# A change to a kernel

A Trainium2 kernel in Tile for eight cores. Each change is traced through the code before it is run; then its result is given, and at the end why.

## The inputs

From the reference program:

~~~python
kernel_name = 'mk_adj_ffn_d2_adj_r2_130863'
~~~

The reference program's inputs, by name, type and shape, before any split over the cores:

~~~text
x: bfloat16 [128, 128, 128]
adj: bfloat16 [128, 128, 128]
L0_gnn_W_w: bfloat16 [128, 128]
L0_gnn_W_b: bfloat16 [128]
L0_gnn_a_w: bfloat16 [256]
L0_gnn_a_b: bfloat16 [1]
L0_ffn_ln_w: bfloat16 [128]
L0_ffn_ln_b: bfloat16 [128]
L0_ffn_W: bfloat16 [128, 128]
L0_ffn_b: bfloat16 [128]
L1_gnn_weight: bfloat16 [256, 128]
L1_gnn_bias: bfloat16 [128]
L1_ffn_Wr: bfloat16 [128, 8]
L1_ffn_br: bfloat16 [8]
L1_ffn_ln_g: bfloat16 [8, 128]
L1_ffn_ln_b: bfloat16 [8, 128]
L1_ffn_W1: bfloat16 [8, 128, 512]
L1_ffn_b1: bfloat16 [8, 512]
L1_ffn_W2: bfloat16 [8, 512, 128]
L1_ffn_b2: bfloat16 [8, 128]
~~~

## The kernel

This version passes the check below. Lines that stand in the diff are not repeated here, as marked.

~~~python
from concourse import mybir
from concourse.masks import make_identity
F32 = mybir.dt.float32
F16 = mybir.dt.float16
BF = mybir.dt.bfloat16
A = mybir.AluOpType
F = mybir.ActivationFunctionType
ET = mybir.EngineType
X_AX = mybir.AxisListType.X
NG = 16
GPG = 4
NGRP = NG // GPG
T = GPG * 128
PC = 2 * GPG
N_IT = 30
EPS = 1e-5
PERIOD = 5820
SCHED = (
    {"mm": 763, "tanh": 1227, "acc": 1854, "silu": 2346, "s1": 3316, "sq": 2973, "msq": 3995, "s2": 3458, "v": 4198, "pow": 4400, "tr": 5563, "sn": 6035, "bias": 4407},
    {"mm": 2424, "tanh": 2887, "acc": 3600, "silu": 4064, "s1": 4691, "sq": 4691, "msq": 5239, "s2": 5155, "v": 5494, "pow": 5696, "tr": 6850, "sn": 7513, "bias": 5297},
    {"mm": 3050, "tanh": 3513, "acc": 4140, "silu": 4604, "s1": 5830, "sq": 5571, "msq": 6169, "s2": 6240, "v": 6579, "pow": 6781, "tr": 7940, "sn": 8404, "bias": 8510},
    {"mm": 4848, "tanh": 5346, "acc": 5973, "silu": 6437, "s1": 7116, "sq": 7064, "msq": 7529, "s2": 7528, "v": 7895, "pow": 8097, "tr": 9687, "sn": 10151, "bias": 7258},
)
def input_shard_spec():
    return {
        "x": (("core_a", "core_b", "hbm"), None, None),
        "adj": (("core_a", "core_b", "hbm"), None, None),
    }
def kernel(tc, ins, outs):
    nc = tc.nc
    out = outs[0]
    with (
        tc.sbuf_pool(name="const", bufs=1) as cp,
        tc.sbuf_pool(name="big", bufs=1) as bp,
        tc.sbuf_pool(name="work", bufs=6) as wp,
        tc.sbuf_pool(name="small", bufs=8) as sp,
        tc.psum_pool(name="pr", bufs=2) as pr,
    ):
        py_cm = tc.psum_pool(name="py", bufs=1)
        py = py_cm.__enter__()
# ... lines 41 to 46 stand in the diff
            t = cp.tile(shape, BF, name="l_" + name)
            eng.dma_start(out=t[:], in_=ap)
            return t
        for g in range(NGRP):
            gs = slice(g * GPG, (g + 1) * GPG)
            nc.sync.dma_start(out=xb[:, gs, :], in_=ins["x"][gs, :, :].rearrange("g n d -> n g d"))
            nc.sync.dma_start(out=ab[:, gs, :], in_=ins["adj"][gs, :, :].rearrange("g n d -> n g d"))
        q = nc.scalar
# ... lines 55 to 60 stand in the diff
        fb = load(q, "fb", [128, 1], ins["L0_ffn_b"][:].rearrange("(p o) -> p o", o=1))
        q = nc.sync
        lng = load(q, "lng", [128, 8], ins["L1_ffn_ln_g"][:, :].rearrange("e d -> d e"))
        lnb = load(q, "lnb", [128, 8], ins["L1_ffn_ln_b"][:, :].rearrange("e d -> d e"))
        w1 = load(q, "w1", [128, 8, 512], ins["L1_ffn_W1"][:, :, :].rearrange("e d h -> d e h"))
        b1r = load(q, "b1r", [1, 8 * 512], ins["L1_ffn_b1"][:, :].flatten().rearrange("(o p) -> o p", o=1))
        gw = load(q, "gw", [128, 2, 128], ins["L1_gnn_weight"][:, :].rearrange("(k d) f -> d k f", k=2))
        wr = load(q, "wr", [128, 8], ins["L1_ffn_Wr"][:, :])
        br_bc = load(q, "br", [128, 8], ins["L1_ffn_br"][:].partition_broadcast(128))
        w2 = load(q, "w2", [128, 8, 4, 128], ins["L1_ffn_W2"][:, :, :].rearrange("e (c h) d -> h e c d", c=4))
        gbrow = cp.tile([128, 128], BF, name="gbrow")
        nc.gpsimd.memset(gbrow[:], 0.0)
        q.dma_start(out=gbrow[0:1, :], in_=ins["L1_gnn_bias"][:].rearrange("(o p) -> o p", o=1))
        b2sel = cp.tile([PC * 8, PC, 128], BF, name="b2sel")
# ... lines 75 to 82 stand in the diff
        nc.vector.tensor_copy(idh[:], id32[:])
        id001 = cp.tile([128, 128], F16, name="id001")
        nc.vector.tensor_scalar(id001[:], id32[:], 0.01, None, A.mult)
        cmh = cp.tile([128, 128], F16, name="cmh")
        nc.vector.tensor_scalar(cmh[:], id32[:], -1.0 / 128, None, A.add)
        def const(name, shape, dt, val):
            t = cp.tile(shape, dt, name=name)
            nc.gpsimd.memset(t[:], val)
            return t
        meanh = const("meanh", [128, 1], F16, 1.0 / 128)
        meanb = const("meanb", [128, 1], BF, 1.0 / 128)
        mhalf = const("mhalf", [128, PC], F32, -0.5)
        onesh = const("onesh", [128, T], F16, 1.0)
        onesb = const("onesb", [1, 128], BF, 1.0 / 128)
        Y = [py.tile([128, T], F32, name="Y%d" % g) for g in range(NGRP)]
        def centre_free(src, name):
            m = cp.tile([128, 1], F32, name=name + "m")
            nc.vector.tensor_reduce(m[:], src, X_AX, A.add)
            nc.vector.tensor_scalar(m[:], m[:], -1.0 / 128, None, A.mult)
# ... lines 102 to 124 stand in the diff
            nc.vector.tensor_tensor(fbias[:], fbias[:], fb[:], A.add)
            p = pr.tile([128, T], F32, name="PR")
            nc.tensor.matmul(p[:, 0:128], wlc[:], id32[:], start=True, stop=True)
            nc.tensor.matmul(p[0:1, 128:256], fbias[:], id32[:], start=True, stop=True)
            nc.scalar.copy(ffn_w[:], p[:, 0:128])
            nc.scalar.copy(fbrow[0:1, :], p[0:1, 128:256])
        gnn_w = cp.tile([128, 256], F16, name="gnn_w")
        wrh = cp.tile([128, 8], F16, name="wrh")
        def prep_gnn():
            p = pr.tile([128, T], F32, name="PR")
            nc.tensor.matmul(p[:, 0:256], cmh[:], gw[:].rearrange("p k f -> p (k f)"), start=True, stop=True)
            nc.tensor.matmul(p[:, 256:264], cmh[:], wr[:], start=True, stop=True)
            nc.scalar.copy(gnn_w[:], p[:, 0:256])
            nc.scalar.copy(wrh[:], p[:, 256:264])
        w1h = cp.tile([128, 8, 512], F16, name="w1h")
        lsub = cp.tile([128, 8], F32, name="lsub")
        lngf = cp.tile([128, 8], F32, name="lngf")
        me = cp.tile([128, 8, 128], F16, name="me")
        def prep_me():
# ... lines 144 to 151 stand in the diff
            nc.tensor.matmul(p[:], onesb[:], b1r[:, e * 512:(e + 1) * 512], start=False, stop=True)
            evac(e, w1h[:, e, :], p[:])
        def evac(which, dst, src):
            if which % 2 == 0:
                nc.scalar.copy(dst, src)
            else:
                nc.vector.tensor_copy(dst, src)
        def pow_half(v, dtype, n=GPG):
            r = sp.tile([128, n], dtype, name="rs%d" % n + str(dtype))
            nc.gpsimd.tensor_tensor(r[:], v, mhalf[:, 0:n], A.pow)
            return r
        def chunk(ap, c):
            return ap[:, c * 128:(c + 1) * 128]
        def comb(ap, j):
            return ap.rearrange("p (i j) -> p j i", j=GPG)[:, j, :]
        def bcast(r16):
            rb = pr.tile([128, T], F16, name="PR")
            for c in range(GPG):
                nc.tensor.transpose(chunk(rb[:], c), r16[:, c:c + 1].to_broadcast([128, 128]), idh[:])
            return rb
        def scale(sT, rb):
            sn = wp.tile([128, T], F16, name="sn")
            nc.vector.tensor_tensor(sn[:], sT, rb[:], A.mult)
# ... lines 175 to 286 stand in the diff
        def f_mm(g, it):
            nc.tensor.matmul(Y[g][:, :], cmh[:] if it == 0 else ffn_w[:], sn_of[g][:], start=(it == 0), stop=True)
        def f_tanh(g, it):
            st = st_of[g] = {}
            st["t"] = wp.tile([128, T], F16, name="t")
            nc.scalar.activation(st["t"][:], Y[g][:, :], F.Tanh)
        def f_acc(g, it):
            nc.tensor.matmul(Y[g][:, :], id001[:], st_of[g]["t"][:], start=False, stop=True, skip_group_check=True)
        def f_silu(g, it):
            s = st_of[g]["s"] = wp.tile([128, T], F16, name="s")
            nc.scalar.activation(s[:], Y[g][:, :], F.Silu)
        def f_s1(g, it):
            s = st_of[g]["s"]
            q = st_of[g]["q1"] = pq.tile([128, 128], F32, name="Q1")
            for c in range(GPG):
                nc.tensor.matmul(q[:, c:c + 1], chunk(s, c), meanh[:], start=True, stop=True)
        def f_msq(g, it):
            m = st_of[g]["msq"] = sp.tile([128, GPG], F32, name="msq")
            nc.scalar.activation(m[:], st_of[g]["q1"][:, 0:GPG], F.Square)
        def f_sq(g, it):
            s = st_of[g]["s"]
            q = st_of[g]["sq"] = wp.tile([128, T], BF, name="sq")
            nc.vector.tensor_tensor(q[:], s[:], s[:], A.mult)
        def f_s2(g, it):
            sq = st_of[g]["sq"]
            q = st_of[g]["q2"] = pq.tile([128, 128], F32, name="Q2")
            for c in range(GPG):
                nc.tensor.matmul(q[:, c:c + 1], chunk(sq, c), meanb[:], start=True, stop=True)
        def f_v(g, it):
            st = st_of[g]
            v = st["v"] = sp.tile([128, GPG], F32, name="v")
            nc.vector.scalar_tensor_tensor(v[:], st["q2"][:, 0:GPG], EPS, st["msq"][:], op0=A.add, op1=A.subtract)
        def f_pow(g, it):
            st_of[g]["r"] = pow_half(st_of[g]["v"][:], F16)
        def f_tr(g, it):
            st_of[g]["rb"] = bcast(st_of[g]["r"])
        def f_sn(g, it):
# ... lines 324 to 468 stand in the diff
        ph = ph_cm.__enter__()
        hs_of = {}
        every = [bp.tile([128, 8, T], BF, name="every%d" % g) for g in range(NGRP)]
        outv = out[:, :, :].rearrange("a n d -> (a n d)").rearrange("(r g p f) -> g p r f", r=8, g=NGRP, p=128)
        def up(g, e):
            hs_of[(g, e)] = []
            for k in range(2):
                hp = ph.tile([128, 2, T], F32, name="hp")
                for j in range(2):
                    hc = 2 * k + j
                    nc.tensor.matmul(hp[:, j, :], w1h[:, e, hc * 128:(hc + 1) * 128], xc_of[g][:], start=True, stop=True)
                h = wp.tile([128, 2, T], F16, name="h")
                nc.scalar.activation(h[:], hp[:], F.Gelu)
                hs_of[(g, e)].append(h)
        def down(g, e):
            hs = hs_of.pop((g, e))
            if e == 0:
                residual(g)
            yp = pr.tile([128, GPG, 128], F32, name="PR")
            for j in range(GPG):
                for hc in range(4):
                    nc.tensor.matmul(yp[:, j, :], chunk(hs[hc // 2][:, hc % 2, :], j), w2[:, e, hc, :], start=(hc == 0), stop=(hc == 3))
            dst = X
            if e == 7:
                dst = bp.tile([128, GPG, 128], BF, name="mine%d" % g)
            for j in range(GPG):
                k = g * GPG + j
                nc.vector.scalar_tensor_tensor(dst[:, j if e == 7 else k, :], yp[:, j, :], gate_of[g // 2][:, (g % 2) * GPG + j, e:e + 1], X[:, k, :], op0=A.mult, op1=A.add)
            return dst
        def send(g, mine):
            with tc.collective(replica_groups=[list(range(8))], shared_outs=[every[g][:]], sems=1) as cc:
                (recv,) = cc.sems
                cc.remote_dma_broadcast_einops(every[g][:], mine[:].rearrange("p j d -> p (j d)"), remote_sem=recv, repeat="R p f -> S p R f")
                cc.wait_inc(recv, 16, acquire=[every[g][:]])
            nc.sync.dma_start(out=outv[g], in_=every[g][:])
# ... lines 504 to 511 stand in the diff
                dst = down(*u)
                if u[1] == 7:
                    send(u[0], dst)
        ph_cm.__exit__(None, None, None)
~~~

## The check

Each version is built for the chip and then run in the instruction-level simulator with its race detector on. The run must end, and the outputs must be finite and agree with the reference within bounds. A version can fail by a data race, a semaphore race, a deadlock, NaN or inf, wrong values, a read of memory that it has not written, or a refusal by the build. The simulator fills memory that was never written with NaN and refuses most reads of bytes that still belong to an earlier tile. Tile gives a tile its slot at its first write; tiles of one tag take their slots in the order in which the code first writes them, while other ready work may be reordered; a deadlock over slots is found when the kernel is built.

## Change 1, to the kernel above

~~~diff
--- before.py
+++ after.py
@@ -41,6 +41,8 @@
         pq_cm = tc.psum_pool(name="pq", bufs=1)
         pq = pq_cm.__enter__()
         everything = {ET.PE, ET.Activation, ET.DVE, ET.Pool}
+        id32 = cp.tile([128, 128], F32, name="id32")
+        make_identity(nc, id32[:])
         xb = bp.tile([128, NG, 128], BF, name="xb")
         ab = bp.tile([128, NG, 128], BF, name="ab")
         def load(eng, name, shape, ap):
@@ -55,6 +57,7 @@
         ww = load(q, "ww", [128, 128], ins["L0_gnn_W_w"][:, :])
         a2 = load(q, "a2", [128, 1], ins["L0_gnn_a_w"][128:256].rearrange("(p o) -> p o", o=1))
         wb = load(q, "wb", [128, 1], ins["L0_gnn_W_b"][:].rearrange("(p o) -> p o", o=1))
+        q = nc.sync
         fw = load(q, "fw", [128, 128], ins["L0_ffn_W"][:, :])
         flw = load(q, "flw", [128, 128], ins["L0_ffn_ln_w"][:].partition_broadcast(128))
         flb = load(q, "flb", [128, 128], ins["L0_ffn_ln_b"][:].partition_broadcast(128))
@@ -75,8 +78,6 @@
         nc.gpsimd.memset(b2sel[:], 0.0)
         for c in range(PC):
             q.dma_start(out=b2sel[8 * c:8 * c + 8, c, :], in_=ins["L1_ffn_b2"][:, :])
-        id32 = cp.tile([128, 128], F32, name="id32")
-        make_identity(nc, id32[:])
         idb = cp.tile([128, 128], BF, name="idb")
         nc.vector.tensor_copy(idb[:], id32[:])
         idh = cp.tile([128, 128], F16, name="idh")
@@ -102,23 +103,24 @@
             o = cp.tile([128, 128], F32, name=name)
             nc.vector.tensor_scalar(o[:], src, m[:, 0:1], None, A.add)
             return o
-        wc = centre_free(ww[:], "wc")
-        a2f = cp.tile([128, 1], F32, name="a2f")
-        nc.vector.tensor_copy(a2f[:], a2[:])
-        nc.tensor.matmul(Y[0][:, 0:128], wc[:], id32[:], start=True, stop=True)
-        nc.tensor.matmul(Y[0][:, 128:129], wc[:], a2f[:], start=True, stop=True)
         gat_w = cp.tile([128, 129], F16, name="gat_w")
-        nc.vector.tensor_copy(gat_w[:], Y[0][:, 0:129])
         wbf = cp.tile([128, 1], F32, name="wbf")
-        nc.vector.tensor_copy(wbf[:], wb[:])
+        def prep_gat():
+            wc = centre_free(ww[:], "wc")
+            a2f = cp.tile([128, 1], F32, name="a2f")
+            nc.vector.tensor_copy(a2f[:], a2[:])
+            nc.vector.tensor_copy(wbf[:], wb[:])
+            nc.tensor.matmul(Y[3][:, 0:128], wc[:], id32[:], start=True, stop=True)
+            nc.tensor.matmul(Y[3][:, 128:129], wc[:], a2f[:], start=True, stop=True)
+            nc.vector.tensor_copy(gat_w[:], Y[3][:, 0:129])
         ffn_w = cp.tile([128, 128], F16, name="ffn_w")
         fbrow = cp.tile([128, 128], F16, name="fbrow")
         nc.gpsimd.memset(fbrow[:], 0.0)
-        wl = cp.tile([128, 128], F32, name="wl")
-        nc.gpsimd.tensor_tensor(wl[:], fw[:], flw[:], A.mult)
-        wlb = cp.tile([128, 128], F32, name="wlb")
-        nc.gpsimd.tensor_tensor(wlb[:], fw[:], flb[:], A.mult)
         def prep_ffn():
+            wl = cp.tile([128, 128], F32, name="wl")
+            nc.gpsimd.tensor_tensor(wl[:], fw[:], flw[:], A.mult)
+            wlb = cp.tile([128, 128], F32, name="wlb")
+            nc.gpsimd.tensor_tensor(wlb[:], fw[:], flb[:], A.mult)
             wlc = centre_free(wl[:], "wlc")
             fbias = cp.tile([128, 1], F32, name="fbias")
             nc.vector.tensor_reduce(fbias[:], wlb[:], X_AX, A.add)
@@ -144,8 +146,8 @@
             nc.gpsimd.tensor_copy(lngf[:], lng[:])
             nc.gpsimd.tensor_tensor(lsub[:], lnb[:], lng[:], A.subtract)
             nc.gpsimd.tensor_scalar(lsub[:], lsub[:], 1.0 / 128, None, A.mult)
-            for e in range(8):
-                nc.gpsimd.tensor_scalar(me[:, e, :], id32[:], lngf[:, e:e + 1], lsub[:, e:e + 1], A.mult, A.add)
+        def prep_me1(e):
+            nc.gpsimd.tensor_scalar(me[:, e, :], id32[:], lngf[:, e:e + 1], lsub[:, e:e + 1], A.mult, A.add)
         def prep_expert(e):
             p = pr.tile([128, T], F32, name="PR")
             nc.tensor.matmul(p[:], me[:, e, :], w1[:, e, :], start=True, stop=False)
@@ -175,112 +177,117 @@
             return sn
         def per_chunk(ap, w):
             return ap.rearrange("p (c o) -> p c o", o=1).to_broadcast([128, ap.shape[1], w])
-        def pair_var(st, srcs, pick=chunk, extra=None, extra2=None):
-            def a():
-                st["sq"] = []
-                for sT in srcs():
-                    sq = wp.tile([128, T], BF, name="sq")
-                    nc.vector.tensor_tensor(sq[:], sT, sT, A.mult)
-                    st["sq"].append(sq)
-                q = st["q1"] = pq.tile([128, 128], F32, name="Q1")
-                for i, sT in enumerate(srcs()):
-                    for c in range(GPG):
-                        k = i * GPG + c
-                        nc.tensor.matmul(q[:, k:k + 1], pick(sT, c), meanh[:], start=True, stop=True)
-                        if extra is not None:
-                            extra(q, k, pick(sT, c))
-            def b():
-                m = st["msq"] = sp.tile([128, PC], F32, name="pmsq")
-                nc.scalar.activation(m[:], st["q1"][:, 0:PC], F.Square)
-                if extra2 is not None:
-                    extra2()
+        events = []
+        def at(t, fn, *args):
+            events.append((t, len(events), fn, args))
+        def seq(t, *items):
+            for dt, fn in items:
+                at(t, fn)
+                t += dt
+            return t
+        def var_steps(st, src, pick=chunk, logits=None):
+            def sq():
+                st["sq"] = wp.tile([128, T], BF, name="sq")
+                nc.vector.tensor_tensor(st["sq"][:], src, src, A.mult)
+            def s1():
+                q = pq.tile([128, 128], F32, name="Q1")
+                for c in range(GPG):
+                    nc.tensor.matmul(q[:, c:c + 1], pick(src, c), meanh[:], start=True, stop=True)
+                if logits is not None:
+                    logits[0](q)
+                m = st["msq"] = sp.tile([128, GPG], F32, name="msq")
+                nc.scalar.activation(m[:], q[:, 0:GPG], F.Square)
+                if logits is not None:
+                    logits[1](q)
+            def s2():
                 q = st["q2"] = pq.tile([128, 128], F32, name="Q2")
-                for i, sq in enumerate(st["sq"]):
-                    for c in range(GPG):
-                        k = i * GPG + c
-                        nc.tensor.matmul(q[:, k:k + 1], pick(sq[:], c), meanb[:], start=True, stop=True)
-            def c():
-                d = st["d"] = sp.tile([128, PC], F32, name="d0")
-                nc.vector.tensor_tensor(d[:], st["q2"][:, 0:PC], st["msq"][:], A.subtract)
-            return [a, b, c]
-        def clamp_pow(st, key, eps, dtype):
-            v = sp.tile([128, PC], F32, name="v" + key)
+                for c in range(GPG):
+                    nc.tensor.matmul(q[:, c:c + 1], pick(st["sq"][:], c), meanb[:], start=True, stop=True)
+            def d():
+                st["d"] = sp.tile([128, GPG], F32, name="d0")
+                nc.vector.tensor_tensor(st["d"][:], st["q2"][:, 0:GPG], st["msq"][:], A.subtract)
+            return [(20, sq), (440, s1), (310, s2), (200, d)]
+        def clamp(st, key, eps):
+            v = st["v" + key] = sp.tile([128, GPG], F32, name="v" + key)
             nc.vector.tensor_scalar(v[:], st["d"][:], 0.0, eps, A.max, A.add)
-            st[key] = pow_half(v[:], dtype, PC)
-        def weave(*tracks):
-            items = [(lag + i, n, f) for n, (lag, fs) in enumerate(tracks) for i, f in enumerate(fs)]
-            for _, _, f in sorted(items, key=lambda z: z[:2]):
-                f()
         XT = bp.tile([128, NG * 128], F16, name="XT")
         xT = bp.tile([128, NG * 128], F16, name="xT")
         adjT = bp.tile([128, NG, 128], BF, name="adjT")
         sn_of = {}
         def gsl(ap, g):
             return ap[:, g * T:(g + 1) * T]
-        def gat(p):
+        def norm_steps(g):
             st = {}
-            grp = (2 * p, 2 * p + 1)
+            def v():
+                clamp(st, "n", EPS)
+            def pw():
+                st["r"] = pow_half(st["vn"][:], F16)
+            def tr():
+                st["rb"] = bcast(st["r"])
+            def sn():
+                sn_of[g] = scale(gsl(XT, g), st["rb"])
+            return var_steps(st, gsl(XT, g)) + [(228, v), (1102, pw), (520, tr), (460, sn)]
+        def gat(g, t):
+            st = {}
+            Yc = Y[g][:, :].rearrange("p (c d) -> p c d", c=GPG)
             def tr_x():
-                for g in grp:
-                    ps = pr.tile([128, T], BF, name="PR")
-                    for c in range(GPG):
-                        nc.tensor.transpose(chunk(ps[:], c), xb[:, g * GPG + c, :], idb[:])
-                    nc.scalar.copy(gsl(xT, g), ps[:])
+                ps = pr.tile([128, T], BF, name="PR")
+                for c in range(GPG):
+                    nc.tensor.transpose(chunk(ps[:], c), xb[:, g * GPG + c, :], idb[:])
+                nc.scalar.copy(gsl(xT, g), ps[:])
             def tr_adj():
-                for g in grp:
-                    ps = pr.tile([128, T], BF, name="PR")
-                    for c in range(GPG):
-                        nc.tensor.transpose(chunk(ps[:], c), ab[:, g * GPG + c, :], idb[:])
-                    nc.vector.tensor_copy(adjT[:, g * GPG:(g + 1) * GPG, :].rearrange("p g i -> p (g i)"), ps[:])
-            def logit(q, k, xc):
-                nc.tensor.matmul(q[:, 16 + k:17 + k], xc, gat_w[:, 128:129], start=True, stop=True)
+                ps = pr.tile([128, T], BF, name="PR")
+                for c in range(GPG):
+                    nc.tensor.transpose(chunk(ps[:], c), ab[:, g * GPG + c, :], idb[:])
+                st["pa"] = ps
+            def ev_adj():
+                nc.vector.tensor_copy(adjT[:, g * GPG:(g + 1) * GPG, :].rearrange("p g i -> p (g i)"), st["pa"][:])
+            def v():
+                clamp(st, "g", EPS)
+            def pw():
+                st["r"] = pow_half(st["vg"][:], F32)
             def hmm():
-                clamp_pow(st, "r", EPS, F32)
-                for g in grp:
-                    for c in range(GPG):
-                        nc.tensor.matmul(chunk(Y[g], c), chunk(gsl(xT, g), c), gat_w[:, 0:128], start=True, stop=True)
+                for c in range(GPG):
+                    nc.tensor.matmul(chunk(Y[g], c), chunk(gsl(xT, g), c), gat_w[:, 0:128], start=True, stop=True)
+            def ql():
+                q = st["ql"] = pq.tile([128, 128], F32, name="Q2")
+                for c in range(GPG):
+                    nc.tensor.matmul(q[:, c:c + 1], chunk(gsl(xT, g), c), gat_w[:, 128:129], start=True, stop=True)
+            def logit():
+                f = sp.tile([128, GPG], F32, name="f")
+                nc.vector.tensor_tensor(f[:], st["ql"][:, 0:GPG], st["r"][:], A.mult)
+                st["E"] = sp.tile([128, GPG], BF, name="Eb")
+                nc.scalar.activation(st["E"][:], f[:], F.Exp)
             def soft():
-                f = sp.tile([128, PC], F32, name="f")
-                nc.vector.tensor_tensor(f[:], st["q1"][:, 16:16 + PC], st["r"][:], A.mult)
-                st["E"] = sp.tile([128, PC], BF, name="Eb")
-                nc.scalar.activation(st["E"][:], f[:], F.Exp)
-                rE = sp.tile([128, PC], F32, name="rE")
+                rE = st["rE"] = sp.tile([128, GPG], F32, name="rE")
                 nc.vector.tensor_tensor(rE[:], st["E"][:], st["r"][:], A.mult)
-                st["hE"] = []
-                for i, g in enumerate(grp):
-                    hE = wp.tile([128, GPG, 128], BF, name="hE")
-                    nc.vector.tensor_tensor(hE[:], Y[g][:, :].rearrange("p (c d) -> p c d", c=GPG), per_chunk(rE[:, i * GPG:(i + 1) * GPG], 128), A.mult)
-                    st["hE"].append(hE)
+            def soft2():
+                hE = st["hE"] = wp.tile([128, GPG, 128], BF, name="hE")
+                nc.vector.tensor_tensor(hE[:], Yc, per_chunk(st["rE"][:], 128), A.mult)
+            def den():
+                q = st["q3"] = pq.tile([128, 128], F32, name="Q2")
+                for c in range(GPG):
+                    nc.tensor.matmul(q[:, c:c + 1], adjT[:, g * GPG + c, :], st["E"][:, c:c + 1], start=True, stop=True)
             def agg():
-                q = pq.tile([128, 128], F32, name="Q2")
-                for k in range(PC):
-                    nc.tensor.matmul(q[:, k:k + 1], adjT[:, p * PC + k, :], st["E"][:, k:k + 1], start=True, stop=True)
-                rd = sp.tile([128, PC], F32, name="rd")
-                nc.vector.reciprocal(rd[:], q[:, 0:PC])
-                st["o"] = []
-                for i, g in enumerate(grp):
-                    for c in range(GPG):
-                        nc.tensor.matmul(chunk(Y[g], c), adjT[:, g * GPG + c, :], st["hE"][i][:, c, :], start=True, stop=True)
-                    o = wp.tile([128, GPG, 128], F16, name="go")
-                    nc.vector.tensor_tensor(o[:], Y[g][:, :].rearrange("p (c d) -> p c d", c=GPG), per_chunk(rd[:, i * GPG:(i + 1) * GPG], 128), A.mult)
-                    st["o"].append(o)
+                st["rd"] = sp.tile([128, GPG], F32, name="rd")
+                nc.vector.reciprocal(st["rd"][:], st["q3"][:, 0:GPG])
+                for c in range(GPG):
+                    nc.tensor.matmul(chunk(Y[g], c), adjT[:, g * GPG + c, :], st["hE"][:, c, :], start=True, stop=True)
+            def agg2():
+                o = st["o"] = wp.tile([128, GPG, 128], F16, name="go")
+                nc.vector.tensor_tensor(o[:], Yc, per_chunk(st["rd"][:], 128), A.mult)
             def back():
-                for i, g in enumerate(grp):
-                    ps = pr.tile([128, T], F32, name="PR")
-                    for c in range(GPG):
-                        nc.tensor.matmul(chunk(ps[:], c), xb[:, g * GPG + c, :], idb[:], start=True, stop=False)
-                        nc.tensor.matmul(chunk(ps[:], c), st["o"][i][:, c, :], idh[:], start=False, stop=True)
-                    nc.scalar.activation(gsl(XT, g), ps[:], F.Identity, bias=wbf[:, 0:1])
-            return [tr_x, tr_adj] + pair_var(st, lambda: [gsl(xT, g) for g in grp], extra=logit) + [hmm, soft, agg, back]
-        def norm(p):
-            st = {}
-            grp = (2 * p, 2 * p + 1)
-            def pw():
-                clamp_pow(st, "rh", EPS, F16)
-            def ap():
-                for i, g in enumerate(grp):
-                    sn_of[g] = scale(gsl(XT, g), bcast(st["rh"][:, i * GPG:(i + 1) * GPG]))
-            return pair_var(st, lambda: [gsl(XT, g) for g in grp]) + [pw, ap]
+                ps = st["ps"] = pr.tile([128, T], F32, name="PR")
+                for c in range(GPG):
+                    nc.tensor.matmul(chunk(ps[:], c), xb[:, g * GPG + c, :], idb[:], start=True, stop=False)
+                    nc.tensor.matmul(chunk(ps[:], c), st["o"][:, c, :], idh[:], start=False, stop=True)
+            def back2():
+                nc.scalar.activation(gsl(XT, g), st["ps"][:], F.Identity, bias=wbf[:, 0:1])
+            t = seq(t, (1250, tr_x), *var_steps(st, gsl(xT, g)), (228, v))
+            seq(t - 500, (600, tr_adj), (1, ev_adj))
+            seq(t, (300, pw), (492, hmm), (310, ql))
+            t = seq(t + 1102, (470, logit), (200, soft), (417, soft2), (310, den), (625, agg), (727, agg2), (1050, back), (716, back2))
+            return seq(t, *norm_steps(g))
         st_of = {}
         def f_bias(g, it):
             nc.tensor.matmul(Y[g][:, :], fbrow[:], onesh[:], start=True, stop=False)
@@ -324,145 +331,134 @@
             sn_of[g] = scale(st_of[g]["s"][:], st_of[g]["rb"])
         STAGE = {"bias": f_bias, "mm": f_mm, "tanh": f_tanh, "acc": f_acc, "silu": f_silu, "s1": f_s1, "msq": f_msq,
                  "sq": f_sq, "s2": f_s2, "v": f_v, "pow": f_pow, "tr": f_tr, "sn": f_sn}
-        def ffn_end(p):
-            grp = (2 * p, 2 * p + 1)
-            def mm():
-                for g in grp:
-                    nc.tensor.matmul(Y[g][:, :], fbrow[:], onesh[:], start=True, stop=False)
-                    nc.tensor.matmul(Y[g][:, :], idh[:], gsl(XT, g), start=False, stop=False)
-                    nc.tensor.matmul(Y[g][:, :], ffn_w[:], sn_of[g][:], start=False, stop=True)
-            def ev():
-                for g in grp:
-                    evac(g, gsl(XT, g), Y[g][:, :])
-            return [mm, ev]
-        def gnn(p):
-            st = {}
-            grp = (2 * p, 2 * p + 1)
-            def p2():
-                st["p2"] = []
-                for g in grp:
-                    for c in range(GPG):
-                        nc.tensor.matmul(chunk(Y[g], c), chunk(sn_of[g], c), gnn_w[:, 128:256], start=True, stop=True)
-                    t = wp.tile([128, T], BF, name="p2s")
-                    evac(g, t[:], Y[g][:, :])
-                    st["p2"].append(t)
-            def o1():
-                st["o"] = []
-                for g in grp:
-                    o = pr.tile([128, T], F32, name="PR")
-                    nc.tensor.matmul(o[:], gbrow[:], onesh[:], start=True, stop=False)
-                    nc.tensor.matmul(o[:], gnn_w[:, 0:128], sn_of[g][:], start=False, stop=False)
-                    st["o"].append(o)
-            def o2():
-                for i, g in enumerate(grp):
-                    for c in range(GPG):
-                        nc.tensor.matmul(chunk(st["o"][i], c), chunk(st["p2"][i], c), adjT[:, g * GPG + c, :], start=False, stop=(c == GPG - 1))
-            def res():
-                for i, g in enumerate(grp):
-                    o = st["o"][i]
-                    if i == 0:
-                        ro = wp.tile([128, T], F16, name="ro")
-                        nc.scalar.activation(ro[:], o[:], F.Relu)
-                        st["ro"] = ro
-                    else:
-                        nc.vector.scalar_tensor_tensor(gsl(XT, g), o[:], 0.0, gsl(XT, g), op0=A.max, op1=A.add)
-                nc.vector.tensor_tensor(gsl(XT, grp[0]), gsl(XT, grp[0]), st["ro"][:], A.add)
-            return [p2, o1, o2, res]
         xc_of = {}
         gate_of = {}
         gT_of = {}
         X = bp.tile([128, NG, 128], F32, name="X")
-        def route(p):
+        qs_of = [bp.tile([128, PC, 8], F32, name="qs%d" % p) for p in range(2)]
+        r1_of = [bp.tile([128, PC], F32, name="r1%d" % p) for p in range(2)]
+        def mid(g, t):
             st = {}
-            grp = (2 * p, 2 * p + 1)
+            half = slice((g % 2) * GPG, (g % 2 + 1) * GPG)
+            def pre():
+                nc.tensor.matmul(Y[g][:, :], fbrow[:], onesh[:], start=True, stop=False)
+                nc.tensor.matmul(Y[g][:, :], idh[:], gsl(XT, g), start=False, stop=False)
+            def mm():
+                nc.tensor.matmul(Y[g][:, :], ffn_w[:], sn_of[g][:], start=False, stop=True)
+            def ev():
+                evac(g, gsl(XT, g), Y[g][:, :])
+            def p2():
+                for c in range(GPG):
+                    nc.tensor.matmul(chunk(Y[g], c), chunk(sn_of[g], c), gnn_w[:, 128:256], start=True, stop=True)
+            def p2e():
+                st["p2"] = wp.tile([128, T], BF, name="p2s")
+                evac(g, st["p2"][:], Y[g][:, :])
+            def o():
+                o = st["o"] = pr.tile([128, T], F32, name="PR")
+                nc.tensor.matmul(o[:], gbrow[:], onesh[:], start=True, stop=False)
+                nc.tensor.matmul(o[:], gnn_w[:, 0:128], sn_of[g][:], start=False, stop=False)
+                for c in range(GPG):
+                    nc.tensor.matmul(chunk(o, c), chunk(st["p2"], c), adjT[:, g * GPG + c, :], start=False, stop=(c == GPG - 1))
+            def res():
+                nc.vector.scalar_tensor_tensor(gsl(XT, g), st["o"][:], 0.0, gsl(XT, g), op0=A.max, op1=A.add)
+            def log_mm(q):
+                for c in range(GPG):
+                    nc.tensor.matmul(q[:, 16 + 8 * c:24 + 8 * c], comb(gsl(XT, g), c), wrh[:], start=True, stop=True)
+            def log_ev(q):
+                nc.scalar.copy(qs_of[g // 2][:, half, :], q[:, 16:16 + GPG * 8].rearrange("p (c e) -> p c e", e=8))
+            def v():
+                clamp(st, "12", EPS * EPS / (1.0 + EPS))
+                clamp(st, "1", EPS)
+            def pw():
+                st["r12"] = pow_half(st["v12"][:], F16)
+            def pw1():
+                nc.gpsimd.tensor_tensor(r1_of[g // 2][:, half], st["v1"][:], mhalf[:, 0:GPG], A.pow)
+            def tr():
+                st["rb"] = bcast(st["r12"])
+            def sn():
+                st["sn"] = wp.tile([128, T], F16, name="sn")
+                nc.vector.tensor_tensor(st["sn"][:].rearrange("p (j i) -> p j i", j=GPG), gsl(XT, g).rearrange("p (i j) -> p j i", j=GPG),
+                                        st["rb"][:].rearrange("p (j i) -> p j i", j=GPG), A.mult)
+            def pc():
+                nc.tensor.matmul(Y[g][:, :], cmh[:], st["sn"][:], start=True, stop=True)
+            def xcs():
+                xc = xc_of[g] = bp.tile([128, T], F16, name="xc%d" % g)
+                if g % 2 == 0:
+                    nc.scalar.activation(xc[:], Y[g][:, :], F.Copy, bias=1.0, scale=(1.0 + EPS) ** -0.5)
+                else:
+                    nc.vector.tensor_scalar(xc[:], Y[g][:, :], (1.0 + EPS) ** -0.5, 1.0, A.mult, A.add)
+            at(t - 2000, pre)
+            t = seq(t, (460, mm), (720, ev), *norm_steps(g), (625, p2), (700, p2e), (1050, o), (727, res),
+                    *var_steps(st, gsl(XT, g), comb, (log_mm, log_ev)), (330, v), (1102, pw))
+            at(t + 400, pw1)
+            return seq(t, (520, tr), (727, sn), (500, pc), (700, xcs))
+        def gate(p, t):
+            st = {}
             bc = lambda ap: per_chunk(ap, 8)
-            def logit(q, k, xc):
-                nc.tensor.matmul(q[:, 16 + 8 * k:24 + 8 * k], xc, wrh[:], start=True, stop=True)
-            def pw():
-                clamp_pow(st, "r12", EPS * EPS / (1.0 + EPS), F16)
-                clamp_pow(st, "r1", EPS, F32)
-            def copy_q():
-                qs = st["qs"] = sp.tile([128, PC, 8], F32, name="qs")
-                nc.scalar.copy(qs[:], st["q1"][:, 16:16 + PC * 8].rearrange("p (c e) -> p c e", e=8))
-            def ap():
-                for i, g in enumerate(grp):
-                    rb = bcast(st["r12"][:, i * GPG:(i + 1) * GPG])
-                    sn = wp.tile([128, T], F16, name="sn")
-                    nc.vector.tensor_tensor(sn[:].rearrange("p (j i) -> p j i", j=GPG), gsl(XT, g).rearrange("p (i j) -> p j i", j=GPG),
-                                            rb[:].rearrange("p (j i) -> p j i", j=GPG), A.mult)
-                    nc.tensor.matmul(Y[g][:, :], cmh[:], sn[:], start=True, stop=True)
-            def xcs():
-                for i, g in enumerate(grp):
-                    xc = xc_of[g] = bp.tile([128, T], F16, name="xc%d" % g)
-                    if i == 0:
-                        nc.scalar.activation(xc[:], Y[g][:, :], F.Copy, bias=1.0, scale=(1.0 + EPS) ** -0.5)
-                    else:
-                        nc.vector.tensor_scalar(xc[:], Y[g][:, :], (1.0 + EPS) ** -0.5, 1.0, A.mult, A.add)
-            def gate():
-                l = sp.tile([128, PC, 8], F32, name="l")
-                nc.vector.tensor_tensor(l[:], st["qs"][:], bc(st["r1"][:]), A.mult)
-                nc.vector.tensor_tensor(l[:], l[:], br_bc[:].rearrange("p (o e) -> p o e", o=1).to_broadcast([128, PC, 8]), A.add)
-                m1 = sp.tile([128, PC], F32, name="m1")
-                nc.vector.tensor_reduce(m1[:], l[:], X_AX, A.max)
-                e1 = sp.tile([128, PC, 8], F32, name="e1")
-                nc.vector.tensor_tensor(e1[:], l[:], bc(m1[:]), A.is_ge)
-                l2 = sp.tile([128, PC, 8], F32, name="l2")
-                nc.vector.scalar_tensor_tensor(l2[:], e1[:], -1e30, l[:], op0=A.mult, op1=A.add)
-                m2 = sp.tile([128, PC], F32, name="m2")
-                nc.vector.tensor_reduce(m2[:], l2[:], X_AX, A.max)
-                e2 = sp.tile([128, PC, 8], F32, name="e2")
-                nc.vector.tensor_tensor(e2[:], l2[:], bc(m2[:]), A.is_ge)
-                dd = sp.tile([128, PC], F32, name="dd")
-                nc.vector.tensor_tensor(dd[:], m2[:], m1[:], A.subtract)
-                th = sp.tile([128, PC], F32, name="th")
-                nc.scalar.activation(th[:], dd[:], F.Tanh, scale=0.5)
-                st.update(e1=e1, e2=e2, th=th)
-            def gate2():
-                e1, e2, th = st["e1"], st["e2"], st["th"]
-                wa = sp.tile([128, PC], F32, name="wa")
-                nc.vector.tensor_scalar(wa[:], th[:], -0.5, 0.5, A.mult, A.add)
-                wb_ = sp.tile([128, PC], F32, name="wb")
-                nc.vector.tensor_scalar(wb_[:], th[:], 0.5, 0.5, A.mult, A.add)
-                nc.vector.tensor_tensor(e1[:], e1[:], bc(wa[:]), A.mult)
-                nc.vector.tensor_tensor(e2[:], e2[:], bc(wb_[:]), A.mult)
-                gt = gate_of[p] = bp.tile([128, PC, 8], F32, name="gate%d" % p)
-                nc.vector.tensor_tensor(gt[:], e1[:], e2[:], A.add)
-                gb = sp.tile([128, PC * 8], BF, name="gb")
-                nc.gpsimd.tensor_copy(gb[:], gt[:].rearrange("p c e -> p (c e)"))
-                st["gb"] = gb
-            def gate3():
+            new = lambda k, w=8: st.setdefault(k, sp.tile([128, PC, w] if w > 1 else [128, PC], F32, name="g_" + k))
+            tt = nc.vector.tensor_tensor
+            def tr():
                 pt = pr.tile([PC * 8, 128], BF, name="PR")
                 nc.tensor.transpose(pt[:], st["gb"][:], idb[:])
                 gT = gT_of[p] = bp.tile([PC * 8, 128], BF, name="gT%d" % p)
                 nc.vector.tensor_copy(gT[:], pt[:])
-            core = pair_var(st, lambda: [gsl(XT, g) for g in grp], comb, logit, copy_q) + [pw, ap, xcs]
-            return core, [gate, gate2, gate3]
+            def fin():
+                gt = gate_of[p] = bp.tile([128, PC, 8], F32, name="gate%d" % p)
+                tt(gt[:], st["e1"][:], st["e2"][:], A.add)
+                st["gb"] = sp.tile([128, PC * 8], BF, name="gb")
+                nc.gpsimd.tensor_copy(st["gb"][:], gt[:].rearrange("p c e -> p (c e)"))
+            brx = br_bc[:].rearrange("p (o e) -> p o e", o=1).to_broadcast([128, PC, 8])
+            return seq(
+                t,
+                (260, lambda: tt(new("l")[:], qs_of[p][:], bc(r1_of[p][:]), A.mult)),
+                (260, lambda: tt(st["l"][:], st["l"][:], brx, A.add)),
+                (260, lambda: nc.vector.tensor_reduce(new("m1", 1)[:], st["l"][:], X_AX, A.max)),
+                (260, lambda: tt(new("e1")[:], st["l"][:], bc(st["m1"][:]), A.is_ge)),
+                (260, lambda: nc.vector.scalar_tensor_tensor(new("l2")[:], st["e1"][:], -1e30, st["l"][:], op0=A.mult, op1=A.add)),
+                (260, lambda: nc.vector.tensor_reduce(new("m2", 1)[:], st["l2"][:], X_AX, A.max)),
+                (100, lambda: tt(new("dd", 1)[:], st["m2"][:], st["m1"][:], A.subtract)),
+                (150, lambda: tt(new("e2")[:], st["l2"][:], bc(st["m2"][:]), A.is_ge)),
+                (250, lambda: nc.scalar.activation(new("th", 1)[:], st["dd"][:], F.Tanh, scale=0.5)),
+                (80, lambda: nc.vector.tensor_scalar(new("wa", 1)[:], st["th"][:], -0.5, 0.5, A.mult, A.add)),
+                (120, lambda: nc.vector.tensor_scalar(new("wb", 1)[:], st["th"][:], 0.5, 0.5, A.mult, A.add)),
+                (130, lambda: tt(st["e1"][:], st["e1"][:], bc(st["wa"][:]), A.mult)),
+                (260, lambda: tt(st["e2"][:], st["e2"][:], bc(st["wb"][:]), A.mult)),
+                (700, fin),
+                (300, tr),
+            )
         def residual(g):
             pb = pr.tile([128, GPG, 128], F32, name="PR")
             for j in range(GPG):
                 nc.tensor.matmul(pb[:, j, :], comb(gsl(XT, g), j), idh[:], start=True, stop=False)
                 nc.tensor.matmul(pb[:, j, :], gT_of[g // 2][:], b2sel[:, (g % 2) * GPG + j, :], start=False, stop=True)
             nc.vector.tensor_copy(X[:, g * GPG:(g + 1) * GPG, :], pb[:])
-        tail = [prep_gnn] + [lambda e=e: prep_expert(e) for e in range(8)]
-        prep_me()
-        weave((0, gat(0) + norm(0)), (2, gat(1) + norm(1)), (4, [prep_ffn]), (10, tail))
-        events = []
+        def warm_table(func):
+            w = sp.tile([128, 1], F32, name="warm")
+            nc.scalar.activation(w[:], mhalf[:, 0:1], func)
+        at(3200, prep_gat)
+        ready = [gat(g, 4000 + 1460 * g) for g in range(NGRP)]
+        at(9000, prep_ffn)
+        at(ready[3] - 6000, warm_table, F.Silu)
+        base = max(r - SCHED[g]["mm"] for g, r in enumerate(ready))
         for it in range(N_IT):
             for g in range(NGRP):
                 for name, off in SCHED[g].items():
                     if name != "bias" or it < N_IT - 1:
-                        events.append((it * PERIOD + off, name, g, it))
+                        at(base + it * PERIOD + off, STAGE[name], g, it)
+        at(base + 2 * PERIOD, prep_me)
+        for e in range(8):
+            at(base + (e + 3) * PERIOD, prep_me1, e)
+        done = [base + (N_IT - 1) * PERIOD + SCHED[g]["sn"] + 460 for g in range(NGRP)]
+        at(done[0], prep_gnn)
+        at(base + (N_IT - 1) * PERIOD + max(s["silu"] for s in SCHED) + 600, warm_table, F.Gelu)
+        ready = [mid(g, done[g]) for g in range(NGRP)]
+        for e in range(8):
+            at(done[3] + 1500 + 1200 * e, prep_expert, e)
+        for p in range(2):
+            gate(p, ready[2 * p + 1] - 1000)
         with tc.manual_schedule(engines=everything):
-            for _, name, g, it in sorted(events):
-                STAGE[name](g, it)
-        gates = []
-        with tc.manual_schedule(engines=everything):
-            tracks = []
-            for p in range(2):
-                core, gt = route(p)
-                tracks.append((p, ffn_end(p) + norm(p) + gnn(p) + core))
-                gates += gt
-            weave(*tracks)
+            for _, _, fn, args in sorted(events, key=lambda z: z[:2]):
+                fn(*args)
         pq_cm.__exit__(None, None, None)
         py_cm.__exit__(None, None, None)
         ph_cm = tc.psum_pool(name="ph", bufs=3, reuse_waits="tile")
@@ -504,8 +500,6 @@
         units = [(g, e) for g in range(NGRP) for e in range(8)]
         with tc.manual_schedule(engines={ET.PE, ET.Activation, ET.DVE}):
             up(*units[0])
-            for f in gates:
-                f()
             for i, u in enumerate(units):
                 if i + 1 < len(units):
                     up(*units[i + 1])
~~~

### Trace

**Step 1. Hunks in order.**
- `id32` and `make_identity` move up. `q = nc.sync` moves the `fw`, `flw`, `flb`, `fb` loads to the sync queue.
- `prep_gat` wraps the GAT weights and uses bank `Y[3]` in place of `Y[0]`. `wl` and `wlb` move into `prep_ffn`. The `me` loop becomes `prep_me1(e)`.
- `pair_var`, `clamp_pow` and `weave` give way to a timed `events` list. `var_steps`, `clamp`, `norm_steps` and `gat` work per group, with pool tags `Q1`, `Q2` (one slot each) and `PR` (two slots).
- `ffn_end`, `gnn` and `route` become `mid(g, t)`, with new buffers `qs_of`, `r1_of`; the gate becomes `gate(p, t)`.
- One manual schedule over four engines replaces a free section and two schedules. The tail no longer runs `gates`.

**Step 2. Setup names.** Does each moved value have a writer before its reader? `id32` precedes `idb`, `idh`, `cmh`. `at(3200, prep_gat)` sorts before the first `tr_x` at 4000 and writes `gat_w` and `wbf`. Their first readers are `hmm` at 6748 and `back2` at 11349. `Y[3]` is next written by `hmm(3)` at 4000+4380+2748 = 11128, after the copy in `prep_gat`. `prep_ffn` at 9000 writes `ffn_w` and `fbrow`; `f_bias` first reads `fbrow` at base+4407. `prep_me` runs at base+2·5820, `prep_me1(7)` at base+10·5820, and the experts after iteration 29. `evac` is defined before any event is called.

**Step 3. GAT times, relative to 4000+1460g.** Summing `seq`: tr_x 0, sq 1250, s1 1270, s2 1710, d 2020, v 2220, tr_adj 1948, ev_adj 2548, pw 2448, hmm 2748, ql 3240, logit 3550, soft 4020, soft2 4220, den 4637, agg 4947, agg2 5572, back 6299, back2 7349, then norm: sq 8065, s1 8085, s2 8525, d 8835, tr 10365, sn 10885, end 11345. Within a group every reader follows its writer; `ev_adj` at 2548 precedes `den` at 4637.

**Step 4. Can the single `Q2` slot deadlock here?** In manual order, a PE first write that waits for a DVE release hangs if DVE first needs later PE work. With 4000 subtracted, the intervals overlap as follows.
- s2(1) 3170–3480 with ql(0) 3240–3550: PE stops at 3240 until `d(1)` at 3480. DVE has no other operation between, and `s2(1)` is already issued.
- s2(2) 4630–4940, den(0) 4637–4947, ql(1) 4700–5010: the releases are `d(2)`, the reciprocal in `agg(0)`, then `logit(1)`. All are on DVE and in the same order as the writes. `d(2)` also needs the Square at 4190, which is earlier.
- s2(3) 6090, den(1) 6097, ql(2) 6160 repeat that pattern; no DVE operation falls in 6097–6400 before `d(3)`.
- den(2) 7557–7867 with ql(3) 7620–7930: DVE's next release is `agg(2)`.
- Norm s2(0) 8525–8835 and den(3) 9017–9327 stand apart.

Each interval is 310 long, so release order always equals allocation order and no cycle forms among these `Q2` uses. `Q1` is written and read within one event.

**Step 5. `PR` in the GAT part.** The held ranges are adj 1948–2548, 3408–4008, 4868–5468, 6328–6928; back 6299–7349, 7759–8809, 9219–10269, 10679–11729; rb 10365–10885 onwards. `prep_ffn` falls at 5000, beside adj(2). At most two are live at once.

**Step 6. Handover to the loop.** The `ready` values are 15345, 16805, 18265, 19725, and less `mm` they give 14582, 14381, 15215, 14877, so base = 15215. Group 2 enters `f_mm` exactly at 18265, and its `sn` event is 460 earlier. The first loop `Q2`, at base+3458 = 18673, comes after norm d(3) at 4000+4380+8835 = 17215. The order inside iterations keeps `SCHED`; the tie at 4691 is between `s1` and `sq`, which both only read `s`.

**Step 7. Is `pre` too early?** It runs at `t - 2000`, that is `sn` − 1540: 4495, 5973, 6864, 8611 within iteration 29. The last `Y` readers, `silu`, are at 2346, 4064, 4604, 6437. There is no `bias` in iteration 29, so `pre` opens the bank with `start=True`, and `mm` closes it before `ev`. No other matmul enters `Y[g]` between, so the bank-wide clearing that the Trainium skill's PSUM page describes does not touch this group.

**Step 8. `mid` slots.** The done offsets are 6495, 7973, 8864, 10611. `Q2` is held 1640–1950 and 8022–8332 after each: 8135, 9613, 10504, 12251, 14517, 15995, 16886, 18633. None overlap, and the loop's last use ends at 7895. `PR`:
- tr1 9975–10495, 11453–11973, 12344–12864, 14091–14611;
- o 12280–13330, 13758–14808, 14649–15699, 16396–17446;
- tr2 16459–16979, 17937–18457, 18828–19348, 20575–21095;
- experts 12111+1200e.

Two places ask for a third slot. Expert 2 at 14511 meets o(1) and tr1(3): PE waits for `sn(3)` on DVE at 14611, whose transposes were issued at 14091. No DVE operation falls between, and the evacuation for e=2 is on ScalarE. If the slot of o(1) were required instead, `res(1)` at 14808 is likewise reachable.

Expert 4 at 16911 meets o(3) and tr2(0): `sn` of group 0 at 16979 frees one. Waiting for `res(3)` at 17446 would also clear, since d(2) at 17196 and v(2) at 17396 need only s2(2) at 16886, already issued. Both are stalls, not cycles.

**Step 9. Work tiles.** `sn` has six slots; each of four groups holds one at a time (loop sn, norm sn until `o`, route sn until `pc`). `sq`, `p2s`, `hE`, `go` need at most four. The small tags have eight slots and only four groups or two gates.

**Step 10. Gate.** Are both halves of `qs_of` and `r1_of` written before the gate? `log_ev` is at done+7582, `pw1` at 10364, and the gate starts at 11411 after done of the odd group, which is the later one. `half` covers columns 0–3 and 4–7. `new` makes each tile once per `st`, and every `st[...]` follows its `new`. `fin` at 2650 precedes `tr` at 3350; the last is before the schedule ends, so `gate_of`, `gT_of` and `xc_of` exist for `up`, `down` and `residual`.

**Step 11. Operands and values.** `clamp` writes four columns, and `bcast` uses `c` in 0–3. The `pow` operands are SBUF on GpSimd, which the Trainium skill bars only from PSUM. `scalar_tensor_tensor` in `res` has one PSUM tensor input, within that page's limit of one. Relu and residual for even groups merge into the `max`, `add` form used for odd ones: the same value up to rounding. `soft2` and `agg2` have the old arithmetic per group. `warm` writes a tile that nothing reads, from initialised `mhalf`. Pool growth is small, and `ro` is gone.

**Step 12. Weighing.** The riskiest new access is the expert's `PR` first write at 14511 with both slots held; `nc.vector.tensor_tensor(sn[:], sT, rb[:], A.mult)` for group 3, needing only earlier work, closes it. The interleaved `Q2` uses close by equal spacing. No fault was found; the forecast is a pass, with slot deadlock the residual risk.

Verdict before the run: it passes the check (chance of passing: 82 in 100).

### Result

The version passed the check.

## Why change 1 passed

A near version deadlocked:

~~~text
concourse.bass_interp.DeadlockException: Deadlock detected!
Tile Q2_343 (needed by I-344, InstMatmult from kernel.py::205) is waiting for a slot of tag 'Q2' (without tag= or offset=, a tile's tag is its name) of pool 'pq' (bufs=1); all of that tag's slots are held by Q2_332.
If the tiles on a line above must be live at the same time, raise bufs= for their tag or give some of them another tag.
Core 0, ins I-345, InstMatmult from kernel.py::205 deadlocked waiting for instruction I-344, InstMatmult from kernel.py::205 to start in instruction I-345
[cut]
~~~

From that version to this one:

~~~diff
--- before.py
+++ after.py
@@ -250,5 +250,6 @@
                 for c in range(GPG):
                     nc.tensor.matmul(chunk(Y[g], c), chunk(gsl(xT, g), c), gat_w[:, 0:128], start=True, stop=True)
-                q = st["ql"] = pq.tile([128, 128], F32, name="Q1")
+            def ql():
+                q = st["ql"] = pq.tile([128, 128], F32, name="Q2")
                 for c in range(GPG):
                     nc.tensor.matmul(q[:, c:c + 1], chunk(gsl(xT, g), c), gat_w[:, 128:129], start=True, stop=True)
@@ -264,4 +265,5 @@
                 hE = st["hE"] = wp.tile([128, GPG, 128], BF, name="hE")
                 nc.vector.tensor_tensor(hE[:], Yc, per_chunk(st["rE"][:], 128), A.mult)
+            def den():
                 q = st["q3"] = pq.tile([128, 128], F32, name="Q2")
                 for c in range(GPG):
@@ -284,6 +286,6 @@
             t = seq(t, (1250, tr_x), *var_steps(st, gsl(xT, g)), (228, v))
             seq(t - 500, (600, tr_adj), (1, ev_adj))
-            seq(t, (300, pw), (802, hmm))
-            t = seq(t + 1102, (470, logit), (200, soft), (727, soft2), (625, agg), (727, agg2), (1050, back), (716, back2))
+            seq(t, (300, pw), (492, hmm), (310, ql))
+            t = seq(t + 1102, (470, logit), (200, soft), (417, soft2), (310, den), (625, agg), (727, agg2), (1050, back), (716, back2))
             return seq(t, *norm_steps(g))
         st_of = {}
~~~

The weak place is the one-slot tag `Q2` while the four GAT groups overlap 1460 apart. Three tiles share it: the sums of `s2`, `ql` and `den`. In this version `den` has its own event, 310 before `agg`, set by `(417, soft2), (310, den), (625, agg)`. All three holds last 310, so DVE reads them out in the order PE first writes them. With 4000 subtracted, `s2(2)` writes at 4630 and `den(0)` at 4637; their readers, `d(2)` and the reciprocal of `agg(0)`, stand at 4940 and 4947. PE stalls, then goes on.

The near version wrote `q3` inside `soft2`, at 4220, and read it in `agg` at 4947, a hold of 727. `s2(2)` at 4630 then needs the slot that the tile of group 0 keeps until the reciprocal. DVE has `d(2)` at 4940 ahead of that reciprocal, and `d(2)` reads what `s2(2)` writes. That is a cycle.

The message fits: the waiting matmul belongs to `s2`, its tile is `Q2_343`, and the holder `Q2_332` is likely the `q3` tile of group 0. The rule comes from the message and the manual order in the code: one slot, released here by its reader, which must not stand on its engine behind work that needs the waiting tile.

On a chip. No chip run of this version is shown, and a pass in the simulator leaves that open.

The trace in hindsight. The forecast was right, and step 4 decided it: its recounted times 4630, 4637 and 4700, released at 4940, 4947 and 5010, are the place where the near version locked.

Step 2 holds as written: the reader of `wbf` is `back2`, at 4000+7349 = 11349.

The sums in steps 3, 5, 6, 7, 8 and 10 recount as written. Step 12 ranked the `PR` stall at 14511 as riskiest; the near run shows that `Q2` was the tighter place, though step 4 had closed it.

The pass settles the doubt over slot deadlock, for `PR` in step 8 as well as `Q2`. No step rested on left-out lines.

To carry over. When a hand-ordered schedule interleaves groups over a one-slot PSUM tag, list each tile's first write on PE and its releasing read on DVE, and check that the reads come in the order of the writes. A hold that is longer than the others and encloses another group's write and read of that tag closes a cycle.
